# A change to a kernel

A Trainium2 kernel in raw Bass. Each change is traced through the code before it is run; then its result is given, and at the end why.

## The inputs

From the reference program:

~~~python
kernel_name = 'mk_vit_tower_cls_d1_tok_img768_r4_d9675c'
~~~

The reference program's inputs, by name, type and shape:

~~~text
x: float32 [128, 3, 64, 64]
cls_tok: float32 [1, 1, 192]
L0_tok_proj_weight: float32 [192, 3, 32, 32]
L0_tok_proj_bias: float32 [192]
L0_tok_pinv: float32 [256, 1024]
L0_attn_w_qkv: float32 [192, 576]
L0_attn_b_qkv: float32 [576]
L0_attn_w_out: float32 [192, 192]
L0_attn_b_out: float32 [192]
L0_ffn_in_weight: float32 [768, 192]
L0_ffn_in_bias: float32 [768]
L0_ffn_out_weight: float32 [768, 192]
~~~

## The kernel

This version passes the check below. Parts that the changes do not touch are left out, as marked.

~~~python
from contextlib import ExitStack
import concourse.bass as bass
from concourse import mybir
F32 = mybir.dt.float32
F32R = mybir.dt.float32r
ALU = mybir.AluOpType
ACT = mybir.ActivationFunctionType
AX = mybir.AxisListType
P = 128
E = 192
EH = E // 2
HEADS, DK = 12, 16
HH = HEADS // 2
B, C, PIX = 128, 3, 256
OLD = 1024
NP, NT = 16, 17
GB = 16
G = B // GB
GT = GB * NP
TILES = GT // P
QT = GB * NT
QW = QT + 32 - NT
SB = 8
STEPS = GB // SB
HK = HH * NT
HID = 768
HC = HID // P
# ... lines 28 to 31 left out
def vit_tower(nc, xt, wt, pinvt, pbias, cls, wqkv, bqkv, wout, bout, win, bin_, w2, ident, hmask, out_p, out_c):
    with ExitStack() as ctx:
# ... lines 34 to 47 left out
        bqkv_s = sb("bqkv_s", [EH, 6])
        wout_s = sb("wout_s", [EH, 2, E])
        bin_s = sb("bin_s", [P, HC])
        w2_s = sb("w2_s", [P, HC, E])
        pbias_s = sb("pbias_s", [P, E])
# ... lines 53 to 55 left out
        mask_s = sb("mask_s", [EH, HH])
        mhalf = sb("mhalf", [P, TILES + 1])
        x_s = sb("x_s", [P, 2, XC, GT])
        h_s = sb("h_s", [P, TILES, E])
        hcls = sb("hcls", [P, E])
        hb_s = sb("hb_s", [P, G, TILES, E])
# ... lines 62 to 66 left out
        xn1 = sb("xn1", [P, TILES, E])
        xn2 = sb("xn2", [P, TILES + 1, E])
        xs1 = sb("xs1", [P, TILES, 2, E], F32R)
        xs2 = sb("xs2", [P, TILES + 1, 2, E], F32R)
        xT1 = sb("xT1", [P, 3, GT], F32R)
        xT2 = sb("xT2", [P, 3, GT + P], F32R)
        qT = sb("qT", [EH, 2, 2, QW])
        kT = sb("kT", [EH, 2, QT])
        vT = sb("vT", [EH, 2, QT])
        kbd = sb("kbd", [EH, 2, 2, GB, HK])
        vm = sb("vm", [EH, 2, 2, GB, HK])
        vbd = sb("vbd", [HK, 2, 2, 4, EH])
# ... lines 79 to 84 left out
        cx = sb("cx", [P, 2, E])
        cT = sb("cT", [EH, 2, 2, GT])
        cTc = sb("cTc", [EH, 2, B])
        h2 = sb("h2", [P, 2, TILES, E])
        h2c = sb("h2c", [P, E])
        win_raw = wt_s[:, 0:4, :].rearrange("p a b -> p (a b)").rearrange("p (c h) -> p c h", c=3)
        gl = wt_s[:, 4:8, :].rearrange("p a b -> p (a b)").rearrange("p (c h) -> p c h", c=HC)
        os_ = sb("os", [P, 2, TILES, E])
        osc = sb("osc", [P, E])
# ... lines 94 to 101 stand in the diff
        out_done = [sem("out_done0"), sem("out_done1"), sem("out_done2")]
        pe_fold, pe_embed, pe_t1, pe_qkv, pe_s, pe_pt, pe_vbd, pe_pv, pe_ct, pe_o, pe_t2, pe_f1, pe_f2 = map(sem, (
            "pe_fold", "pe_embed", "pe_t1", "pe_qkv", "pe_s", "pe_pt", "pe_vbd", "pe_pv", "pe_ct", "pe_o", "pe_t2",
            "pe_f1", "pe_f2"))
        pe_cls_t, pe_cls_qkv = sem("pe_cls_t"), sem("pe_cls_qkv")
        act_x1, act_qkv, act_exp, act_pt, act_vbd, act_ct, act_x2, act_g, act_hi1, act_hi2, act_w = map(sem, (
            "act_x1", "act_qkv", "act_exp", "act_pt", "act_vbd", "act_ct", "act_x2", "act_g", "act_hi1", "act_hi2",
            "act_w"))
        act_cls_x, act_cls_hi, act_cls_qkv = map(sem, ("act_cls_x", "act_cls_hi", "act_cls_qkv"))
        dve_fold, dve_h, dve_xn, dve_lo, dve_k, dve_v, dve_sub, dve_cx, dve_h2, dve_xn2, dve_lo2, dve_out = map(sem, (
            "dve_fold", "dve_h", "dve_xn", "dve_lo", "dve_k", "dve_v", "dve_sub", "dve_cx", "dve_h2", "dve_xn2",
            "dve_lo2", "dve_out"))
        dve_ve, dve_chain, dve_cls_xn, dve_cls_lo, dve_init, dve_w = map(sem, (
            "dve_ve", "dve_chain", "dve_cls_xn", "dve_cls_lo", "dve_init", "dve_w"))
        pool_rstd, pool_hb = sem("pool_rstd"), sem("pool_hb")
        ITER = range(-2, G + 1)
        order = [("cls", 0)]
        for i in ITER:
            if i >= 1:
                order.append(("ln2", i - 1))
            if i + 2 < G:
                order.append(("ln1", i + 2))
        nth = {what: n + 1 for n, what in enumerate(order)}
        block = ctx.enter_context(nc.Block())
        @block.sync
        def _(sp):
            def load_x(g):
                if g >= 2:
                    sp.wait_ge(pe_embed, TILES * (g - 1))
                sp.dma_start(x_s[:, g % 2], xt[g]).then_inc(x_in[g % 2], 16)
            for k in range(OC):
                sp.dma_start(wt_s[:, k], wt[:, k]).then_inc(w_in[k], 16)
                if k % 2 == 0:
# ... lines 135 to 145 stand in the diff
                if g + 5 < G:
                    load_x(g + 5)
                sp.wait_ge(dve_out, TILES * (g + 1))
                sp.dma_start(out_p[g], os_[:, g % 2]).then_inc(out_done[g % 2], 16)
            sp.wait_ge(dve_out, TILES * G + 1)
            sp.dma_start(out_c, osc[:]).then_inc(out_done[2], 16)
            sp.wait_ge(out_done[0], 16 * (G // 2))
            sp.wait_ge(out_done[1], 16 * (G // 2))
            sp.wait_ge(out_done[2], 16)
        @block.tensor
        def _(pe):
            def mm(out, lhsT, rhs, start, stop):
                return pe.matmul(out, lhsT, rhs, start=start, stop=stop)
            def split_product(out, hi, lo, cols, xT, n):
                mm(out, hi[:, 0, cols], xT[:, 0, 0:n], True, False)
                mm(out, lo[:, 0, cols], xT[:, 0, 0:n], False, False)
                mm(out, lo[0:E - P, 1, cols], xT[0:E - P, 1, 0:n], False, False)
                mm(out, hi[:, 1, cols], xT[:, 1, 0:n], False, False)
                return mm(out, hi[:, 2, cols], xT[:, 2, 0:n], False, True)
            def fold(k):
                pe.wait_ge(w_in[k], 32 if k % 2 == 0 else 16)
                for ph in range(2):
                    for n in range(2):
                        last = mm(fold_ps[2 * ph + n][:, 0:288], pinv_s[:, k, ph * P:(ph + 1) * P],
                                  wt_s[:, k, n * 288:(n + 1) * 288], k == 0, k == OC - 1)
                        if k == OC - 1:
                            last.then_inc(pe_fold, 1)
            def embed(g, t, bank):
                if t == 0:
                    pe.wait_ge(x_in[g % 2], 16 * (g // 2 + 1))
                for c in range(XC):
                    last = mm(bank[:, 0:E], x_s[:, g % 2, c, t * P:(t + 1) * P], wf[:, c % 2, c // 2, :],
                              c == 0, c == XC - 1)
                last.then_inc(pe_embed, 1)
            def turn(bank, xs, t):
                src = xs[:, t].rearrange("p a e -> p (a e)")
                for c in range(3):
                    last = pe.transpose(bank[:, c * P:(c + 1) * P].bitcast(F32R), src[:, c * P:(c + 1) * P], id_r[:, :])
                return last
            def project(bank, f, n, at=0):
                for m in range(2):
                    last = split_product(bank[0:EH, at + m * n:at + (m + 1) * n], wqkv_hi, wqkv_lo,
                                         slice(f * E + m * EH, f * E + (m + 1) * EH), xT1, n)
                return last
            def scores(s):
                g = s // STEPS
                pe.wait_ge(dve_k, g + 1)
                if s >= 1:
                    pe.wait_ge(dve_sub, s)
                for tl in range(2):
                    for j in range(4):
                        b = (s % STEPS) * SB + tl * 4 + j
                        for hf in range(2):
                            last = mm(s_ps[32 * j:32 * j + 32, tl * 204 + hf * HK:tl * 204 + (hf + 1) * HK],
                                      qT[:, g % 2, hf, b * NT:b * NT + 32], kbd[:, g % 2, hf, b, :], True, True)
                last.then_inc(pe_s, 1)
            def v_blocks(s, q):
                g, n = s // STEPS, 4 * s + q
                tl, hf = q // 2, q % 2
                if q == 0:
                    pe.wait_ge(dve_v, g + 1)
                if n >= 2:
                    pe.wait_ge(act_vbd, n - 1)
                for j in range(4):
                    b = (s % STEPS) * SB + tl * 4 + j
                    last = pe.transpose(v_ps[q % 2][0:HK, j * EH:(j + 1) * EH], vm[:, g % 2, hf, b, :],
                                        id_s[0:EH, 0:EH])
                last.then_inc(pe_vbd, 1)
            def p_transposes(s):
                pe.wait_ge(act_exp, s + 1)
                if s >= 1:
                    pe.wait_ge(act_ct, s)
                for tl in range(2):
                    for hf in range(2):
                        last = pe.transpose(a_ps[0:HK, (tl * 2 + hf) * P:(tl * 2 + hf + 1) * P],
                                            pexp[:, tl, hf * HK:(hf + 1) * HK], id_s[:, :])
                last.then_inc(pe_pt, 1)
            def pv(s):
                pe.wait_ge(act_pt, s + 1)
                pe.wait_ge(act_vbd, 4 * s + 4)
                for tl in range(2):
                    for hf in range(2):
                        for j in range(4):
                            last = mm(a_ps[32 * j:32 * j + 32, tl * E + hf * EH:tl * E + (hf + 1) * EH],
                                      pT[:, tl, hf, 32 * j:32 * j + 32], vbd[:, tl, hf, j, :], True, True)
                last.then_inc(pe_pv, 1)
            def c_transposes(s):
                pe.wait_ge(dve_cx, s + 1)
                for tl in range(2):
                    for hf in range(2):
                        last = pe.transpose(a_ps[0:EH, (hf * 2 + tl) * P:(hf * 2 + tl + 1) * P],
                                            cx[:, tl, hf * EH:(hf + 1) * EH], id_s[:, :])
                last.then_inc(pe_ct, 1)
            def out_proj(bank, lhs, t):
                for kc in range(2):
                    last = mm(bank[:, 0:E], lhs[:, kc, t * P:(t + 1) * P], wout_s[:, kc, :], kc == 0, kc == 1)
                last.then_inc(pe_o, 1)
            def ffn1(bank, f):
                for m in range(2):
                    last = split_product(bank[:, m * GT:(m + 1) * GT], win_hi, win_lo,
                                         slice((2 * f + m) * P, (2 * f + m + 1) * P), xT2, GT)
                last.then_inc(pe_f1, 1)
            def ffn2(bank, t):
                for c in range(HC):
                    last = mm(bank[:, 0:E], gl[:, c, t * P:(t + 1) * P], w2_s[:, c, :], c == 0, c == HC - 1)
                last.then_inc(pe_f2, 1)
            for k in range(4):
                fold(k)
            pe.wait_ge(dve_cls_lo, 1)
            turn(d_ps[0], xs1, 0).then_inc(pe_cls_t, 1)
            fold(4)
            fold(5)
            pe.wait_ge(act_cls_x, 1)
            pe.wait_ge(dve_w, 1)
            for f in range(3):
                last = project(d_ps[1], f, GB, at=f * 2 * GB)
            last.then_inc(pe_cls_qkv, 1)
# ... lines 263 to 330 stand in the diff
                        pe.wait_ge(dve_h, TILES * a + 2)
                    turn(d_ps[1], xs2, 0)
                    if prj:
                        pe.wait_ge(act_qkv, 3 * p + 1)
# ... lines 335 to 344 stand in the diff
                        pe.wait_ge(dve_w, 2)
# ... lines 346 to 389 stand in the diff
        @block.scalar
        def _(act):
            act.dma_start(hcls[:], cls.partition_broadcast(P)).then_inc(cls_in, 16)
            act.dma_start(wqkv_raw[:], wqkv).then_inc(wqkv_in, 16)
            for dst, src in ((id_s[:], ident), (mask_s[:], hmask), (bqkv_s[:], bqkv),
                             (pbias_s[:], pbias.partition_broadcast(P)), (bout_s[:], bout.partition_broadcast(P))):
                act.dma_start(dst, src).then_inc(small_in, 16)
            def exp(s):
                act.wait_ge(dve_sub, s + 1)
                if s >= 1:
                    act.wait_ge(pe_pt, s)
                act.activation(pexp[:], ssub[:], ACT.Exp, scale=SCALE).then_inc(act_exp, 1)
            def p_out(s):
                act.wait_ge(pe_pt, s + 1)
                act.activation(pT[:].rearrange("p a b q -> p (a b q)"), a_ps[0:HK, :], ACT.Copy).then_inc(act_pt, 1)
            def v_out(s, q):
                n = 4 * s + q
                act.wait_ge(pe_vbd, n + 1)
                if q == 0 and s >= 1:
                    act.wait_ge(pe_pv, s)
                act.activation(vbd[:, q // 2, q % 2].rearrange("p j e -> p (j e)"),
                               v_ps[q % 2][0:HK, 0:4 * EH], ACT.Copy).then_inc(act_vbd, 1)
            def c_out(s):
                g = s // STEPS
                act.wait_ge(pe_ct, s + 1)
                if s % STEPS == 0 and g >= 2:
                    act.wait_ge(pe_o, TILES * (g - 1))
                src = a_ps[0:EH, :].rearrange("p (h b q) -> p h b q", h=2, q=32)
                dst = cT[:, g % 2, :, (s % STEPS) * P:(s % STEPS + 1) * P].rearrange("p h (b q) -> p h b q", q=NP)
                act.activation(dst, src[:, :, :, 0:NP], ACT.Copy)
                act.activation(cTc[:, :, s * SB:(s + 1) * SB], src[:, :, :, NP], ACT.Copy).then_inc(act_ct, 1)
            def with_bias(f, m, src, dst):
                return act.activation(dst, src, ACT.Identity, bias=bqkv_s[:, 2 * f + m:2 * f + m + 1])
            def images(f, r, m):
                return (qT[:, r, m, 0:QT], kT[:, m, :], vT[:, m, :])[f].rearrange("p (b t) -> p b t", t=NT)
            def qkv_out(g, f):
                act.wait_ge(pe_qkv, 3 * g + f + 1)
                if f == 0 and g >= 2:
                    act.wait_ge(pe_s, STEPS * (g - 1))
# ... lines 429 to 435 stand in the diff
                return act.activation(xT[:, :, t * P:(t + 1) * P],
                                      bank[:, 0:3 * P].rearrange("p (c t) -> p c t", c=3), ACT.Copy)
            def high(xs, xn, n):
                return act.activation(xs[:, 0:n, 0, :], xn[:, 0:n, :], ACT.Copy)
            def gelu(g, f):
                act.wait_ge(pe_f1, 3 * g + f + 1)
                if f == 0 and g >= 1:
                    act.wait_ge(pe_f2, TILES * g)
                for m in range(2):
                    last = act.activation(gl[:, 2 * f + m, 0:GT], d_ps[(3, 0, 1)[f]][:, m * GT:(m + 1) * GT],
                                          ACT.Gelu, bias=bin_s[:, 2 * f + m:2 * f + m + 1])
                last.then_inc(act_g, 1)
# ... lines 448 to 450 left out
            high(xs1, xn1, 1).then_inc(act_cls_hi, 1)
            act.wait_ge(wqkv_in, 16)
            act.activation(wqkv_hi[:], wqkv_raw[:], ACT.Copy).then_inc(act_w, 1)
            act.wait_ge(pe_cls_t, 1)
            turn_out(d_ps[0], xT1, 0).then_inc(act_cls_x, 1)
            act.wait_ge(dve_init, 1)
            act.wait_ge(pe_cls_qkv, 1)
            for f in range(3):
                for m in range(2):
                    for r in range(2 if f == 0 else 1):
# ... lines 461 to 504 stand in the diff
                    act.activation(win_hi[:], win_raw, ACT.Copy).then_inc(act_w, 1)
                if fin:
                    act.wait_ge(pe_t2, d + 1)
                    if d >= 1:
# ... lines 509 to 536 stand in the diff
            for c in range(HC):
                act.wait_ge(pe_f1, 3 * (G - 1) + c + 1)
                act.activation(gl[:, c, :], tail_ps[c][:, 0:GT + P], ACT.Gelu,
                               bias=bin_s[:, c:c + 1]).then_inc(act_g, 1)
        @block.vector
        def _(dve):
            linked = [0]
            def link(ins):
# ... lines 545 to 547 left out
            def stats(src, ln, n):
                for t in range(n):
                    link(dve.bn_stats(st[:, ln, t, :], src(t)))
                for t in range(n):
                    ins = dve.bn_aggr(mv[:, ln, t, :], st[:, ln, t, :])
                link(ins)
                dve.tensor_scalar(ve[:, ln, 0:n], mv[:, ln, 0:n, 1], EPS, None, ALU.add).then_inc(dve_ve, 1)
            def normalise(src, dst, ln, n, what):
                dve.wait_ge(pool_rstd, nth[what])
                for t in range(n):
                    ins = dve.tensor_scalar(dst[:, t, :], src(t), mv[:, ln, t, 0:1], rstd[:, ln, t:t + 1],
                                            ALU.subtract, ALU.mult)
                return ins
            def low(xs, xn, n):
                return dve.tensor_tensor(xs[:, 0:n, 1, :], xn[:, 0:n, :], xs[:, 0:n, 0, :].bitcast(F32), ALU.subtract)
            def softmax_top(s):
                dve.wait_ge(pe_s, s + 1)
                sc = s_ps[:, 0:2 * HEADS * NT].rearrange("p (h k) -> p h k", k=NT)
                link(dve.tensor_reduce(smax[:], sc, AX.X, ALU.max))
                if s >= 1:
                    dve.wait_ge(act_exp, s)
                dve.tensor_tensor(ssub[:].rearrange("p a (h k) -> p (a h) k", k=NT), sc,
                                  smax[:].unsqueeze(2).to_broadcast([P, 2 * HEADS, NT]),
                                  ALU.subtract).then_inc(dve_sub, 1)
            def softmax_sum(s):
                dve.wait_ge(act_exp, s + 1)
                link(dve.tensor_reduce(ssum[:], pexp[:].rearrange("p a (h k) -> p (a h) k", k=NT), AX.X, ALU.add))
                dve.reciprocal(rinv[:], ssum[:]).then_inc(dve_chain, 1)
                linked[0] += 1
                return linked[0]
            def context(s, summed):
                dve.wait_ge(pe_pv, s + 1)
                dve.wait_ge(dve_chain, summed)
                if s >= 1:
                    dve.wait_ge(pe_ct, s)
                dve.tensor_tensor(cx[:].rearrange("p a (h d) -> p (a h) d", d=DK),
                                  a_ps[:, 0:2 * E].rearrange("p (h d) -> p h d", d=DK),
                                  rinv[:].unsqueeze(2).to_broadcast([P, 2 * HEADS, DK]),
                                  ALU.mult).then_inc(dve_cx, 1)
            def masks(g, src, dst, f, done):
                dve.wait_ge(act_qkv, 3 * g + f + 1)
                if g >= 2:
                    if f == 1:
                        dve.wait_ge(pe_s, STEPS * (g - 1))
                    else:
                        dve.wait_ge(pe_vbd, 4 * STEPS * (g - 1))
                for h in range(HH):
                    ins = dve.tensor_scalar(
                        dst[:, g % 2, :, :, h * NT:(h + 1) * NT].rearrange("p a b t -> p (a b) t"),
                        src[:].rearrange("p a (b t) -> p (a b) t", t=NT), mask_s[:, h:h + 1], None, ALU.mult)
# ... lines 598 to 604 left out
            stats(lambda t: hcls[:], 0, 1)
            normalise(lambda t: hcls[:], xn1, 0, 1, ("cls", 0)).then_inc(dve_cls_xn, 1)
            dve.wait_ge(act_cls_hi, 1)
            low(xs1, xn1, 1).then_inc(dve_cls_lo, 1)
            dve.wait_ge(act_w, 1)
            dve.tensor_tensor(wqkv_lo[:], wqkv_raw[:, 0:2], wqkv_hi[:, 0:2].bitcast(F32),
                              ALU.subtract).then_inc(dve_w, 1)
            for n in range(4):
                dve.wait_ge(pe_fold, n + 1)
# ... lines 614 to 627 stand in the diff
                        dve.wait_ge(pe_o, TILES * d + t + 1)
                        dve.tensor_tensor(h2[:, d % 2, t, :], d_ps[t][:, 0:E], hb_s[:, d, t, :],
# ... lines 630 to 696 stand in the diff
            normalise(lambda t: last_h2[t], xn2, 1, TILES + 1, ("ln2", d)).then_inc(dve_xn2, 1)
# ... lines 698 to 708 stand in the diff
                pool.wait_ge(dve_ve, nth[what])
                pool.tensor_tensor(rstd[:, ln, 0:n], ve[:, ln, 0:n], mhalf[:, 0:n], ALU.pow).then_inc(pool_rstd, 1)
            pool.wait_ge(dve_init, 1)
            inverse_root(0, 1, ("cls", 0))
            pool.wait_ge(small_in, 16 * 5)
            pool.wait_ge(cls_in, 16)
            pool.tensor_tensor(hbcls[:], hcls[:], bout_s[:], ALU.add)
            for i in ITER:
                a, d = i + 2, i - 1
                if d >= 0:
                    inverse_root(1, TILES + (d == G - 1), ("ln2", d))
                if a < G:
                    inverse_root(0, TILES, ("ln1", a))
                    pool.tensor_tensor(hb_s[:, a], h_s[:], bout_s[:].unsqueeze(1).to_broadcast([P, TILES, E]),
                                       ALU.add).then_inc(pool_hb, 1)
def kernel(x, cls_tok, L0_tok_proj_weight, L0_tok_proj_bias, L0_tok_pinv, L0_attn_w_qkv, L0_attn_b_qkv,
# ... lines 725 to 732 left out
    xp = np.asarray(x).reshape(G, GB, C, 4, 16, 4, 16).transpose(0, 2, 4, 6, 1, 3, 5)
    xp = xp.reshape(G, XC, P, GT).transpose(0, 2, 1, 3)
    wt = np.asarray(L0_tok_proj_weight).reshape(E, C, OC, P).transpose(3, 2, 1, 0).reshape(P, OC, C * E)
    pinvt = np.asarray(L0_tok_pinv).reshape(PIX, OC, P).transpose(2, 1, 0)
    arrays = {
# ... lines 738 to 740 left out
        "bqkv": lay(np.asarray(L0_attn_b_qkv).reshape(6, EH).T),
        "wout": lay(np.asarray(L0_attn_w_out).reshape(2, EH, E).transpose(1, 0, 2)),
# ... lines 743 to 751 left out
    out_p = nc.dram_tensor("out_p", [G, P, TILES, E], F32, kind="ExternalOutput").ap()
# ... lines 753 to 755 left out
    patches = np.asarray(r["out_p"]).transpose(0, 2, 1, 3).reshape(B, NP, E)
    return np.concatenate([np.asarray(r["out_c"]).reshape(B, 1, E), patches], axis=1)
~~~

## The check

Each version is built for the chip and then run in the instruction-level simulator with its race detector on. The run must end, and the outputs must be finite and agree with the reference within bounds. A version can fail by a data race, a semaphore race, a deadlock, NaN or inf, wrong values, a read of memory that it has not written, or a refusal by the build. The simulator fills memory that was never written with NaN and refuses most reads of bytes that still belong to an earlier tile.

## Change 1, to the kernel above

~~~diff
--- before.py
+++ after.py
@@ -94,8 +94,13 @@
         d_ps = [pb("d0"), pb("d1"), pb("d2"), pb("d3")]
         s_ps, a_ps = pb("s_ps"), pb("a_ps")
         v_ps = [pb("v0"), pb("v1")]
-        tail_ps = [d_ps[1], d_ps[2], s_ps, a_ps, d_ps[0], d_ps[3]]
+        tail_ps = [d_ps[0], d_ps[1], s_ps, a_ps, d_ps[2], d_ps[3]]
+        last_ps = [v_ps[0], v_ps[1], d_ps[0]]
         fold_ps = [s_ps, a_ps, v_ps[0], v_ps[1]]
+        def qkv_bank(p, f):
+            return d_ps[(2, 3, 0 if p else 1)[f]]
+        def turn_bank(p, t):
+            return d_ps[t + (2 if p else 0)]
         w_in = [sem(f"w_in{k}") for k in range(OC)]
         x_in = [sem("x_in0"), sem("x_in1")]
         cls_in, small_in, wqkv_in, late_in, win_in = map(sem, ("cls_in", "small_in", "wqkv_in", "late_in", "win_in"))
@@ -135,11 +140,11 @@
                     sp.dma_start(pinv_s[:, k:k + 2], pinvt[:, k:k + 2]).then_inc(w_in[k], 16)
             load_x(0)
             load_x(1)
+            load_x(2)
             sp.wait_ge(pe_fold, 4)
             sp.dma_start(win_raw, win).then_inc(win_in, 16)
             for dst, src in ((wout_s[:], wout), (bin_s[:], bin_), (w2_s[:], w2)):
                 sp.dma_start(dst, src).then_inc(late_in, 16)
-            load_x(2)
             load_x(3)
             load_x(4)
             for g in range(G):
@@ -263,68 +268,88 @@
             fold(6)
             fold(7)
             pe.wait_ge(dve_fold, 4)
-            for i in ITER:
-                att, prj, emb, fin = 0 <= i < G, 0 <= i + 1 < G, i + 2 < G, i >= 1
+            def project_group(p, f):
+                pe.wait_ge(act_x1, p + 1)
+                if f < 2 and p == 0:
+                    pe.wait_ge(dve_h, 2 * TILES)
+                project(qkv_bank(p, f), f, GT).then_inc(pe_qkv, 1)
+            def embed_group(a, t):
+                if t == 0 and a >= 3:
+                    pe.wait_ge(dve_h2, TILES * (a - 2))
+                if a == 0:
+                    pe.wait_ge(act_cls_qkv, 1)
+                if a == 2 and t == 1:
+                    pe.wait_ge(act_qkv, 3)
+                embed(a, t, d_ps[t + (2 if a == 1 else 0)])
+            def turn_group(p):
+                pe.wait_ge(dve_lo, p + 1)
+                if p == 0:
+                    pe.wait_ge(dve_h, TILES)
+                if p >= 3:
+                    pe.wait_ge(dve_out, TILES * (p - 2))
+                turn(turn_bank(p, 0), xs1, 0)
+                turn(turn_bank(p, 1), xs1, 1).then_inc(pe_t1, 1)
+            def second_ffn(e, t):
+                if t == 0:
+                    pe.wait_ge(act_g, 3 * e + 3)
+                ffn2(d_ps[2 + t], t)
+            for a in range(2):
+                for t in range(TILES):
+                    embed_group(a, t)
+            turn_group(0)
+            for f in range(3):
+                project_group(0, f)
+            for i in range(G):
+                prj, emb, fin = i + 1 < G, i + 2 < G, i >= 1
                 p, a, d = i + 1, i + 2, i - 1
                 s0, s1 = STEPS * i, STEPS * i + 1
-                if i == G:
-                    break
-                if fin:
+                if i == 0:
+                    embed_group(a, 0)
+                    embed_group(a, 1)
+                scores(s0)
+                if i >= 1:
+                    c_transposes(s0 - 1)
+                if i >= 2:
+                    second_ffn(i - 2, 0)
+                if i == 0:
+                    turn_group(p)
+                v_blocks(s0, 0)
+                v_blocks(s0, 1)
+                if i >= 2:
+                    second_ffn(i - 2, 1)
+                if i == 0:
+                    project_group(p, 0)
+                if fin:
+                    if d == 0:
+                        pe.wait_ge(late_in, 16 * 3)
                     pe.wait_ge(act_ct, STEPS * (d + 1))
-                if att:
-                    scores(s0)
-                if fin:
-                    if d >= 1:
-                        pe.wait_ge(act_g, 3 * d)
-                    else:
-                        pe.wait_ge(late_in, 16 * 3)
                     out_proj(d_ps[0], cT[:, d % 2], 0)
                     out_proj(d_ps[1], cT[:, d % 2], 1)
-                if att:
-                    v_blocks(s0, 0)
-                    v_blocks(s0, 1)
-                if prj and i >= 0:
-                    pe.wait_ge(dve_lo, p + 1)
-                    if d >= 1:
-                        pe.wait_ge(dve_out, TILES * d)
-                    turn(d_ps[2], xs1, 0)
-                    turn(d_ps[3], xs1, 1).then_inc(pe_t1, 1)
-                if att:
-                    v_blocks(s0, 2)
-                    v_blocks(s0, 3)
-                if emb:
-                    if fin:
-                        pe.wait_ge(dve_h2, TILES * d + 2)
-                    if i == -2:
-                        pe.wait_ge(act_cls_qkv, 1)
-                    if i == 0:
-                        pe.wait_ge(act_qkv, 3)
-                    embed(a, 0, d_ps[0] if i != -1 else d_ps[2])
-                if att:
-                    p_transposes(s0)
-                if emb:
-                    embed(a, 1, d_ps[1] if i != -1 else d_ps[3])
-                if prj and i < 0:
-                    pe.wait_ge(dve_lo, p + 1)
-                    pe.wait_ge(dve_h, TILES)
-                    turn(d_ps[0], xs1, 0)
-                    turn(d_ps[1], xs1, 1).then_inc(pe_t1, 1)
-                if att:
-                    pv(s0)
-                if prj:
-                    pe.wait_ge(act_x1, p + 1)
-                    if i < 0:
-                        pe.wait_ge(dve_h, 2 * TILES)
-                    project(d_ps[2], 0, GT).then_inc(pe_qkv, 1)
-                    project(d_ps[3], 1, GT).then_inc(pe_qkv, 1)
-                if att:
-                    c_transposes(s0)
-                if prj:
+                v_blocks(s0, 2)
+                v_blocks(s0, 3)
+                if prj and i >= 1:
+                    turn_group(p)
+                p_transposes(s0)
+                if i == 0:
+                    project_group(p, 1)
+                if emb and i >= 1:
+                    embed_group(a, 0)
+                pv(s0)
+                if i == 0:
+                    project_group(p, 2)
+                if emb and i >= 1:
+                    embed_group(a, 1)
+                if prj and i >= 1:
+                    project_group(p, 0)
+                    project_group(p, 1)
+                c_transposes(s0)
+                if prj and i >= 1:
                     if emb:
                         pe.wait_ge(dve_h, TILES * a + 1)
-                    elif fin:
+                    else:
                         pe.wait_ge(dve_h2, TILES * d + 1)
-                    project(d_ps[0], 2, GT).then_inc(pe_qkv, 1)
+                    project_group(p, 2)
+                scores(s1)
                 if fin:
                     pe.wait_ge(dve_lo2, d + 1)
                     if emb:
@@ -335,10 +360,8 @@
                     else:
                         pe.wait_ge(dve_out, TILES * d)
                     turn(d_ps[2], xs2, 1).then_inc(pe_t2, 1)
-                if att:
-                    scores(s1)
-                    v_blocks(s1, 0)
-                    v_blocks(s1, 1)
+                v_blocks(s1, 0)
+                v_blocks(s1, 1)
                 if fin:
                     pe.wait_ge(act_x2, d + 1)
                     if d == 0:
@@ -346,44 +369,38 @@
                     if prj:
                         pe.wait_ge(act_qkv, 3 * p + 2)
                     ffn1(d_ps[3], 0)
-                if att:
-                    v_blocks(s1, 2)
-                    v_blocks(s1, 3)
+                v_blocks(s1, 2)
+                v_blocks(s1, 3)
                 if fin:
                     if prj:
                         pe.wait_ge(act_qkv, 3 * p + 3)
                     ffn1(d_ps[0], 1)
-                if att:
-                    p_transposes(s1)
+                p_transposes(s1)
                 if fin:
                     ffn1(d_ps[1], 2)
-                if att:
-                    pv(s1)
-                if fin:
-                    pe.wait_ge(act_g, 3 * d + 3)
-                    ffn2(d_ps[2], 0)
-                if att:
-                    c_transposes(s1)
-                if fin:
-                    ffn2(d_ps[3], 1)
+                pv(s1)
+            c_transposes(STEPS * G - 1)
             pe.wait_ge(act_g, 3 * (G - 1))
+            second_ffn(G - 2, 0)
             pe.wait_ge(act_ct, STEPS * G)
             out_proj(d_ps[0], cT[:, (G - 1) % 2], 0)
             out_proj(d_ps[1], cT[:, (G - 1) % 2], 1)
-            pe.wait_ge(dve_out, TILES * (G - 1))
-            out_proj(d_ps[2], cTc, 0)
+            out_proj(s_ps, cTc, 0)
+            second_ffn(G - 2, 1)
             pe.wait_ge(dve_lo2, G)
-            turn(d_ps[3], xs2, 0)
-            turn(v_ps[0], xs2, 1)
-            turn(v_ps[1], xs2, 2).then_inc(pe_t2, 1)
+            turn(v_ps[0], xs2, 0)
+            turn(v_ps[1], xs2, 1)
+            turn(a_ps, xs2, 2).then_inc(pe_t2, 1)
             pe.wait_ge(act_x2, G)
             for c in range(HC):
+                if c == 4:
+                    pe.wait_ge(dve_out, TILES * (G - 1))
                 split_product(tail_ps[c][:, 0:GT + P], win_hi, win_lo, slice(c * P, (c + 1) * P), xT2,
                               GT + P).then_inc(pe_f1, 1)
             for c in range(HC):
                 pe.wait_ge(act_g, 3 * (G - 1) + c + 1)
                 for t in range(TILES + 1):
-                    last = mm((v_ps[0], v_ps[1], d_ps[1])[t][:, 0:E], gl[:, c, t * P:(t + 1) * P], w2_s[:, c, :],
+                    last = mm(last_ps[t][:, 0:E], gl[:, c, t * P:(t + 1) * P], w2_s[:, c, :],
                               c == 0, c == HC - 1)
                     if c == HC - 1:
                         last.then_inc(pe_f2, 1)
@@ -429,7 +446,7 @@
                 if f > 0 and g >= 1:
                     act.wait_ge((dve_k, dve_v)[f - 1], g)
                 for m in range(2):
-                    src = d_ps[(2, 3, 0)[f]][0:EH, m * GT:(m + 1) * GT].rearrange("p (b t) -> p b t", t=NP)
+                    src = qkv_bank(g, f)[0:EH, m * GT:(m + 1) * GT].rearrange("p (b t) -> p b t", t=NP)
                     last = with_bias(f, m, src, images(f, g % 2, m)[:, :, 0:NP])
                 last.then_inc(act_qkv, 1)
             def turn_out(bank, xT, t):
@@ -461,44 +478,62 @@
                         last = with_bias(f, m, d_ps[1][0:EH, (2 * f + m) * GB:(2 * f + m + 1) * GB],
                                          images(f, r, m)[:, :, NP])
             last.then_inc(act_cls_qkv, 1)
-            for i in ITER:
-                att, prj, emb, fin = 0 <= i < G, 0 <= i + 1 < G, i + 2 < G, i >= 1
+            def turned_1(p):
+                act.wait_ge(pe_t1, p + 1)
+                if p >= 1:
+                    act.wait_ge(pe_qkv, 3 * p)
+                for t in range(TILES):
+                    last = turn_out(turn_bank(p, t), xT1, t)
+                last.then_inc(act_x1, 1)
+            def high_1(a):
+                act.wait_ge(dve_xn, a + 1)
+                if a >= 1:
+                    act.wait_ge(pe_t1, a)
+                high(xs1, xn1, TILES).then_inc(act_hi1, 1)
+            high_1(0)
+            turned_1(0)
+            qkv_out(0, 0)
+            qkv_out(0, 1)
+            high_1(1)
+            qkv_out(0, 2)
+            for i in range(G):
+                prj, emb, fin = i + 1 < G, i + 2 < G, i >= 1
                 p, a, d = i + 1, i + 2, i - 1
                 s0, s1 = STEPS * i, STEPS * i + 1
-                if i == G:
-                    break
-                if att:
+                if i >= 1:
+                    c_out(s0 - 1)
+                if i == 0:
+                    turned_1(p)
+                    exp(s0)
+                    v_out(s0, 0)
+                    v_out(s0, 1)
+                else:
                     v_out(s0, 0)
                     v_out(s0, 1)
                     exp(s0)
-                if prj:
-                    act.wait_ge(pe_t1, p + 1)
-                    if p >= 1:
-                        act.wait_ge(pe_qkv, 3 * p)
-                    for t in range(TILES):
-                        last = turn_out(d_ps[t + (2 if i >= 0 else 0)], xT1, t)
-                    last.then_inc(act_x1, 1)
-                if att:
-                    v_out(s0, 2)
-                    v_out(s0, 3)
+                v_out(s0, 2)
+                v_out(s0, 3)
+                if prj and i >= 1:
+                    turned_1(p)
+                if i == 0:
+                    qkv_out(p, 0)
+                p_out(s0)
+                if i == 0:
+                    high_1(a)
+                    qkv_out(p, 1)
+                    qkv_out(p, 2)
                 if fin:
                     act.wait_ge(dve_xn2, d + 1)
                     if d >= 1:
                         act.wait_ge(pe_t2, d)
                     high(xs2, xn2, TILES).then_inc(act_hi2, 1)
-                if att:
-                    p_out(s0)
-                if prj:
+                if prj and i >= 1:
                     qkv_out(p, 0)
                     qkv_out(p, 1)
-                if att:
-                    c_out(s0)
-                if emb:
-                    act.wait_ge(dve_xn, a + 1)
-                    if a >= 1:
-                        act.wait_ge(pe_t1, a)
-                    high(xs1, xn1, TILES).then_inc(act_hi1, 1)
-                if prj:
+                c_out(s0)
+                if emb and i >= 1:
+                    high_1(a)
+                if prj and i >= 1:
                     qkv_out(p, 2)
                 if i == 0:
                     act.wait_ge(win_in, 16)
@@ -509,28 +544,23 @@
                         act.wait_ge(pe_f1, 3 * d)
                     turn_out(d_ps[1], xT2, 0)
                     turn_out(d_ps[2], xT2, 1).then_inc(act_x2, 1)
-                if att:
-                    v_out(s1, 0)
-                    v_out(s1, 1)
-                    exp(s1)
-                    v_out(s1, 2)
-                    v_out(s1, 3)
+                v_out(s1, 0)
+                v_out(s1, 1)
+                exp(s1)
+                v_out(s1, 2)
+                v_out(s1, 3)
+                p_out(s1)
                 if fin:
                     if d == 0:
                         act.wait_ge(late_in, 16 * 3)
-                    gelu(d, 0)
-                    gelu(d, 1)
-                if att:
-                    p_out(s1)
-                if fin:
-                    gelu(d, 2)
-                if att:
-                    c_out(s1)
+                    for f in range(3):
+                        gelu(d, f)
+            c_out(STEPS * G - 1)
             act.wait_ge(dve_xn2, G)
             act.wait_ge(pe_t2, G - 1)
             high(xs2, xn2, TILES + 1).then_inc(act_hi2, 1)
             act.wait_ge(pe_t2, G)
-            for t, bank in enumerate((d_ps[3], v_ps[0], v_ps[1])):
+            for t, bank in enumerate((v_ps[0], v_ps[1], a_ps)):
                 last = turn_out(bank, xT2, t)
             last.then_inc(act_x2, 1)
             act.wait_ge(pe_f2, TILES * (G - 1))
@@ -614,14 +644,58 @@
                 dve.tensor_copy(wf[:, n // 2].rearrange("p c e -> p (c e)")[:, (n % 2) * 288:(n % 2 + 1) * 288],
                                 fold_ps[n][:, 0:288]).then_inc(dve_fold, 1)
             dve.wait_ge(small_in, 16 * 5)
-            for i in ITER:
-                att, prj, emb, fin = 0 <= i < G, 0 <= i + 1 < G, i + 2 < G, i >= 1
+            def embedded(a, t):
+                dve.wait_ge(pe_embed, TILES * a + t + 1)
+                if a >= 1 and t == 0:
+                    dve.wait_ge(pool_hb, a)
+                dve.tensor_tensor(h_s[:, t, :], d_ps[t + (2 if a == 1 else 0)][:, 0:E], pbias_s[:],
+                                  ALU.add).then_inc(dve_h, 1)
+            def norm_stats_1(a):
+                dve.wait_ge(dve_h, TILES * (a + 1))
+                stats(lambda t: h_s[:, t, :], 0, TILES)
+            def norm_1(a):
+                if a >= 1:
+                    dve.wait_ge(act_hi1, a)
+                normalise(lambda t: h_s[:, t, :], xn1, 0, TILES, ("ln1", a)).then_inc(dve_xn, 1)
+            def low_1(a):
+                dve.wait_ge(dve_xn, a + 1)
+                dve.wait_ge(act_hi1, a + 1)
+                low(xs1, xn1, TILES).then_inc(dve_lo, 1)
+            def finished(e, t):
+                if e >= 2 and t == 0:
+                    dve.wait_ge(out_done[e % 2], 16 * (e // 2))
+                dve.wait_ge(pe_f2, TILES * e + t + 1)
+                dve.tensor_tensor(os_[:, e % 2, t, :], d_ps[2 + t][:, 0:E], h2[:, e % 2, t, :],
+                                  ALU.add).then_inc(dve_out, 1)
+            for t in range(TILES):
+                embedded(0, t)
+            norm_stats_1(0)
+            norm_1(0)
+            low_1(0)
+            for t in range(TILES):
+                embedded(1, t)
+            norm_stats_1(1)
+            norm_1(1)
+            dve.wait_ge(act_cls_qkv, 1)
+            masks(0, kT, kbd, 1, dve_k)
+            low_1(1)
+            masks(0, vT, vm, 2, dve_v)
+            for i in range(G):
+                prj, emb, fin = i + 1 < G, i + 2 < G, i >= 1
                 p, a, d = i + 1, i + 2, i - 1
                 s0, s1 = STEPS * i, STEPS * i + 1
-                if i == G:
-                    break
-                if att:
-                    softmax_top(s0)
+                softmax_top(s0)
+                if i == 0:
+                    embedded(a, 0)
+                    embedded(a, 1)
+                if i >= 2:
+                    finished(i - 2, 0)
+                summed = softmax_sum(s0)
+                if i >= 2:
+                    finished(i - 2, 1)
+                if i == 0:
+                    norm_stats_1(a)
+                    norm_1(a)
                 if fin:
                     dve.wait_ge(pool_hb, d + 1)
                     for t in range(TILES):
@@ -630,67 +704,42 @@
                                           ALU.add).then_inc(dve_h2, 1)
                     dve.wait_ge(dve_h2, TILES * (d + 1))
                     stats(lambda t: h2[:, d % 2, t, :], 1, TILES)
-                if att:
-                    summed = softmax_sum(s0)
-                if fin:
                     if d >= 1:
                         dve.wait_ge(act_hi2, d)
                     normalise(lambda t: h2[:, d % 2, t, :], xn2, 1, TILES, ("ln2", d)).then_inc(dve_xn2, 1)
                     dve.wait_ge(dve_xn2, d + 1)
-                if emb:
-                    for t in range(TILES):
-                        dve.wait_ge(pe_embed, TILES * a + t + 1)
-                        if a >= 1 and t == 0:
-                            dve.wait_ge(pool_hb, a)
-                        dve.tensor_tensor(h_s[:, t, :], d_ps[t + (2 if i == -1 else 0)][:, 0:E], pbias_s[:],
-                                          ALU.add).then_inc(dve_h, 1)
-                        if t == 0 and fin:
-                            dve.wait_ge(act_hi2, d + 1)
-                            low(xs2, xn2, TILES).then_inc(dve_lo2, 1)
-                elif fin:
+                if emb and i >= 1:
+                    embedded(a, 0)
+                context(s0, summed)
+                if fin:
                     dve.wait_ge(act_hi2, d + 1)
                     low(xs2, xn2, TILES).then_inc(dve_lo2, 1)
+                if emb and i >= 1:
+                    embedded(a, 1)
+                    norm_stats_1(a)
+                    norm_1(a)
+                if prj:
+                    masks(p, kT, kbd, 1, dve_k)
                 if emb:
-                    dve.wait_ge(dve_h, TILES * (a + 1))
-                    stats(lambda t: h_s[:, t, :], 0, TILES)
-                if att:
-                    context(s0, summed)
-                if emb:
-                    if a >= 1:
-                        dve.wait_ge(act_hi1, a)
-                    normalise(lambda t: h_s[:, t, :], xn1, 0, TILES, ("ln1", a)).then_inc(dve_xn, 1)
-                    dve.wait_ge(dve_xn, a + 1)
-                    dve.wait_ge(act_hi1, a + 1)
-                    low(xs1, xn1, TILES).then_inc(dve_lo, 1)
-                if prj:
-                    if i == -1:
-                        dve.wait_ge(act_cls_qkv, 1)
-                    masks(p, kT, kbd, 1, dve_k)
+                    low_1(a)
+                softmax_top(s1)
                 if i == 0:
                     dve.wait_ge(act_w, 2)
                     dve.tensor_tensor(win_lo[:], win_raw[:, 0:2], win_hi[:, 0:2].bitcast(F32),
                                       ALU.subtract).then_inc(dve_w, 1)
-                if att:
-                    softmax_top(s1)
-                    summed = softmax_sum(s1)
+                summed = softmax_sum(s1)
                 if prj:
                     masks(p, vT, vm, 2, dve_v)
-                if att:
-                    context(s1, summed)
-                if fin:
-                    if d >= 2:
-                        dve.wait_ge(out_done[d % 2], 16 * (d // 2))
-                    for t in range(TILES):
-                        dve.wait_ge(pe_f2, TILES * d + t + 1)
-                        dve.tensor_tensor(os_[:, d % 2, t, :], d_ps[2 + t][:, 0:E], h2[:, d % 2, t, :],
-                                          ALU.add).then_inc(dve_out, 1)
+                context(s1, summed)
+            finished(G - 2, 0)
             d = G - 1
             last_h2 = [h2[:, d % 2, 0, :], h2[:, d % 2, 1, :], h2c[:]]
             last_hb = [hb_s[:, d, 0, :], hb_s[:, d, 1, :], hbcls[:]]
             last_os = [os_[:, d % 2, 0, :], os_[:, d % 2, 1, :], osc[:]]
             for t in range(TILES + 1):
                 dve.wait_ge(pe_o, TILES * d + t + 1)
-                dve.tensor_tensor(last_h2[t], d_ps[t][:, 0:E], last_hb[t], ALU.add).then_inc(dve_h2, 1)
+                dve.tensor_tensor(last_h2[t], (d_ps[0], d_ps[1], s_ps)[t][:, 0:E], last_hb[t],
+                                  ALU.add).then_inc(dve_h2, 1)
             dve.wait_ge(dve_h2, TILES * G + 1)
             stats(lambda t: last_h2[t], 1, TILES + 1)
             dve.wait_ge(act_hi2, d)
@@ -698,11 +747,11 @@
             dve.wait_ge(dve_xn2, G)
             dve.wait_ge(act_hi2, G)
             low(xs2, xn2, TILES + 1).then_inc(dve_lo2, 1)
+            finished(G - 2, 1)
             dve.wait_ge(out_done[d % 2], 16 * (d // 2))
             for t in range(TILES + 1):
                 dve.wait_ge(pe_f2, TILES * d + t + 1)
-                dve.tensor_tensor(last_os[t], (v_ps[0], v_ps[1], d_ps[1])[t][:, 0:E], last_h2[t],
-                                  ALU.add).then_inc(dve_out, 1)
+                dve.tensor_tensor(last_os[t], last_ps[t][:, 0:E], last_h2[t], ALU.add).then_inc(dve_out, 1)
         @block.gpsimd
         def _(pool):
             def inverse_root(ln, n, what):
~~~

### Trace

1. Inventory, in diff order.
- Bank tables: `tail_ps` is reordered. New are `last_ps` (v0, v1, d0), `qkv_bank` (d2, d3, then d0, or d1 for p=0) and `turn_bank` (d0/d1 for p=0, else d2/d3).
- SP: `load_x(2)` moves ahead of the `pe_fold` wait.
- PE: the prologue is unrolled into `embed_group`, `turn_group` and `project_group`. `second_ffn` moves one iteration later, and `c_transposes(s1)` moves to the next iteration. i=0 gets its own interleaving, and the tail moves to s_ps, v0, v1, a_ps.
- ACT: `qkv_out` uses `qkv_bank`; new helpers `turned_1` and `high_1`; new order; c_out(s1) is deferred.
- DVE: helpers `embedded`, `norm_stats_1`, `norm_1`, `low_1`, `finished`; new order; the tail reads s_ps and `last_ps`.

2. SP. Does the earlier `load_x(2)` block the start? It waits `pe_embed` >= 2, which needs `dve_fold` 4, and that needs only `w_in` and the folds, all issued earlier. `win` is still loaded after `pe_fold` 4. `load_x(5)` waits `pe_embed` 8 (group 3, i=1), then `dve_out` 2 arrives at i=2, and group 6 is needed only at i=4. No cycle here.

3. Prologue banks.
- embed(0) goes to d0/d1 after `act_cls_qkv` 1; embed(1) goes to d2/d3.
- turn_group(0) overwrites d0/d1 after `dve_h` 2 and `dve_lo` 1.
- project(0,0) and (0,1) overwrite d2/d3 after `dve_h` 4, closed by `if f < 2 and p == 0`.
- project(0,2) overwrites d1 after `act_x1` 1.
- For xs1, `high_1(1)` waits `pe_t1` 1 and `low_1(1)` waits `act_hi1` 2. For xT1, turned_1(1) waits `pe_qkv` 3.

The prologue is ordered.

4. i=0, PE, bank by bank.
- embed(2,0) writes d0. Its last reader was turned_1(0), covered by `act_x1` 1.
- embed(2,1) writes d1 after `pe.wait_ge(act_qkv, 3)`, which covers project(0,2).
- turn_group(1) writes d2/d3. The readers qkv_out(0,0) and (0,1) are covered, since scores(0) waited `dve_k` 1 and masks(0,kT) waited `act_qkv` 2.
- project(1,0) to d2 and project(1,1) to d3 follow `act_x1` 2.

5. i=0, `project_group(p, 2)` with p=1. `qkv_bank(1, 2)` is `d_ps[0]`. That bank holds embed(2,0), whose reader is DVE `embedded(2, 0)`: `d_ps[t + (2 if a == 1 else 0)][:, 0:E]`, i.e. d0, incrementing `dve_h` to 5. Which wait puts that read before the projection? Inside `project_group` the only one is `act_x1` >= 2, because `f < 2 and p == 0` is false. The wait `pe.wait_ge(dve_h, TILES * a + 1)` stands under `if prj and i >= 1`, so i=0 skips it. The removed code ran it at i=0, since `emb` is true there.

6. Can another PE wait imply `dve_h` 5? The PE waits before the projection are followed in turn.
- `dve_k` 1, `dve_lo` 2 and `dve_v` 1 are all incremented before the DVE loop starts.
- `act_x1` 2 comes from turned_1(1), which waits `pe_t1` 2 and `pe_qkv` 3.
- `act_exp` 1 comes from exp(0), which waits `dve_sub` 1. That is softmax_top(0), the instruction just before `embedded(2, 0)`.
- `act_vbd` 4 comes from v_out(0,0..3), which wait only on `pe_vbd`.
- `act_pt` 1 comes from p_out(0), which waits `pe_pt` 1. ACT ahead of it also ran qkv_out(1,0), which waits `pe_qkv` 4; with g=1 and f=0 it has no other wait.
- high_1(2), which would wait `dve_xn` 3 and so carry the read, stands after p_out(0) on ACT.
- The first PE wait that implies the read is `dve_cx` 1 in c_transposes(0), and that comes after `project_group(p, 2)`.

Nothing orders the DVE read of d0 before the PE write of d0. `embedded(2, 0)` also waits `pool_hb` 2, so it can be late. The Trainium skill's PSUM page requires two engines on one bank and quadrant to be semaphore-guarded, even at different addresses. The projection writes partitions 0 to 95 of that bank. The finding is a read against an overwrite, with no edge between them.

7. Does embed(2,1) in d1 have the same gap? Its next overwrite is out_proj(d1) at i=1, after c_transposes(1) waited `dve_cx` 2, which stands after `embedded(2, 1)` on the DVE queue. qkv_out(1,2) of d0 finishes before `act_ct` 2. These close.

8. Middle trip, i=2.
- second_ffn(0) writes d2/d3 after `act_g` 3.
- out_proj(1) writes d0/d1 after gelus 1 and 2 of group 0, covered by the same wait.
- turn_group(3) waits `dve_out` 2, so finished(0) has read both banks.
- embed(4) waits `dve_h2` 4.
- project(3,2) waits `dve_h` 9 for d0.
- ffn1 has `act_qkv` 11 and 12.
- gelu(1,0) waits `pe_f2` 2 before it rewrites gl.

At i=7, turn(d2) waits `dve_out` 12, which finished(5) gives.

9. Deadlock check.
- i=0: ACT high_1(2) needs `dve_xn` 3, which DVE gives before context(0). qkv_out(1,1) and (1,2) need `dve_k` 1 and `dve_v` 1.
- i=1: PE out_proj needs `act_ct` 2, which c_out(1) gives first on ACT. DVE embedded(3,0) needs PE embed after `act_exp` 3, and exp(2) is already past. context(2) needs pv(2), which needs p_out(2), which comes after turned_1(2).
- Pool order cls, ln1 0, 1, 2, ln2 0, ln1 3 equals the DVE order of stats.

No cycle appears.

10. Tail.
- s_ps is free after `act_ct` 16. a_ps is free likewise.
- tail banks d2/d3 wait `dve_out` 14 at c=4, and finished(6,1) stands before the final outputs.
- `last_ps[2]` is d0, which is `tail_ps[0]`; its gelu is covered by `act_g` 22.
- os_ parity waits are `out_done` 48 on each side.

The tail holds.

11. Weighing. The rest of the schedule closes, and no wrong count, new hang or illegal operand was found. One fault remains: at i=0, project(1,2) into d0 is not ordered after DVE's read of embed(2,0) from d0. On a typical schedule the read finishes early, so values may well be right, but the race detector asks for an ordering edge and none exists. The forecast is a data race on PSUM bank d0 during the first loop trip.

Verdict before the run: it fails with a data race (chance of passing: 10 in 100).

### Result

The version failed with a data race.

~~~text
PsumBankConflict: PSUM bank conflict (core 0): PE WRITE(d0) and the earlier DVE READ(d0) both use PSUM bank 0, partitions 0-31, and nothing orders them: the earlier instruction is DVE instruction #50 and engine PE is only synchronized with DVE instructions through #49.
Prior Instruction I-2882 : DVE TensorTensor wait:S[pool_hb]>=2 out=[dt.float32@h_s_set:[[384, 128], [1, 192]]] in=[dt.float32@d0_set:[[512, 128], [1, 192]], dt.float32@pbias_s_set:[[192, 128], [1, 192]]] op=AluOpType.add  update:S[dve_h]++1
Current Instruction I-357 :  PE Matmult wait:S[act_x1]>=2 out=[dt.float32@d0_set:[[512, 96], [1, 256]]] in=[dt.float32r@xT1_set:[[768, 128], [1, 256]], dt.float32r@wqkv_hi_set+384:[[1728, 128], [1, 96]]] start_tensor_calc=True stop_tensor_calc=False tile_size=(128, 128) tile_position=(0, 0) 
~~~

## Trying a fix

Step 5 found this fault. DVE instruction #50 is `embedded(2, 0)`, marked by `pool_hb` >= 2; the PE Matmult with `act_x1` >= 2 opens `project_group(1, 2)` in d0. PE knows DVE only through #49. A repair can supply `dve_h` >= 5 before that write.

~~~diff
--- before.py
+++ after.py
@@ -337,4 +337,5 @@
                 pv(s0)
                 if i == 0:
+                    pe.wait_ge(dve_h, TILES * a + 1)
                     project_group(p, 2)
                 if emb and i >= 1:
~~~

The fifth `dve_h` increment is the one on the d0 read, so the wait orders it before the projection. It cannot block: `embedded(2, 0)` needs `pe_embed` 5, `pe_s` 1 and `pool_hb` 2, all produced without this projection. The sixth increment follows on the same queue, so the count is safe. The remaining risk is a fault that the first report hid in later trips or the tail; the bank walk finds none. Chance of passing: 86 in 100.

The patched version passed the check.

The run confirms the cause and that no other fault hid behind it in the simulator; the patched version was not run on a chip. The one added wait cures the fault with no more order than the bank needs. It gives up only the freedom of PE to start this projection before the read is done. The same wait inside `project_group`, for `f == 2 and p == 1`, would serve as well; that form was not run.

## Why change 1 failed

The Trainium skill's PSUM page decides the case: two engines on one bank and quadrant need a semaphore between them. Before the change, the wait on `TILES * a + 1` stood under `if prj:` and `if emb:`, so it also guarded the projection at i = 0. The page says the hardware does not arbitrate, so an overlap there would raise an error or spoil data; that timing is not run.

The trace in hindsight. The forecast of a data race was right, and by the right cause. Steps 5 and 6 decide the case, and both hold.

Step 2 is false where it says that `dve_fold` 4 "needs only `w_in` and the folds". DVE first waits on `act_cls_hi` and `act_w`, and PE on `dve_cls_lo`, `act_cls_x` and `dve_w`, before the last folds are done. None of these needs `load_x(2)`, so the step's conclusion stands.

The pass of the patched version bears out, for the simulator, the conclusions of steps 7 to 10. The remark in step 11 that values may well be right stays open, not run.

To carry over. When a loop trip is peeled off with its own instruction order, list each wait that the general branch keeps under a new condition. For each bank the peeled trip rewrites, find the wait that implies the last reader's completion.
